# A change to a kernel

A Trainium2 kernel in raw Bass. Each change is traced through the code before it is run; then its result is given, and at the end why.

## The inputs

From the reference program:

~~~python
kernel_name = 'mk_decoder_preln_d1_seqx_r2_241b6b'
~~~

The reference program's inputs, by name, type and shape:

~~~text
x: float32 [8, 224, 512]
ctx_1024: float32 [8, 750, 512]
L0_attn_mask: int32 [2, 1024]
L0_attn_q_w: float32 [512, 512]
L0_attn_q_b: float32 [512]
L0_attn_k_w: float32 [512, 512]
L0_attn_k_b: float32 [512]
L0_attn_v_w: float32 [512, 512]
L0_attn_v_b: float32 [512]
L0_attn_out_w: float32 [512, 512]
L0_attn_out_b: float32 [512]
L0_xattn_Wq: float32 [512, 512]
L0_xattn_bq: float32 [512]
L0_xattn_Wkv: float32 [512, 1024]
L0_xattn_bkv: float32 [1024]
L0_xattn_Wo: float32 [512, 512]
L0_xattn_bo: float32 [512]
L0_ffn_Wr: float32 [8, 512]
L0_ffn_br: float32 [8]
L0_ffn_Wl1: float32 [8, 512, 2048]
L0_ffn_bl1: float32 [8, 2048]
L0_ffn_Wl2: float32 [8, 1024, 512]
L0_ffn_bl2: float32 [8, 512]
L0_ffn_biases_N: float32 [8]
~~~

## The kernel

This version passes the check below. Parts that the changes do not touch are left out, as marked.

~~~python
from contextlib import ExitStack
import numpy as np
import concourse.bass as bass
from concourse import mybir
F32 = mybir.dt.float32
F32R = mybir.dt.float32r
I32 = mybir.dt.int32
U32 = mybir.dt.uint32
ALU = mybir.AluOpType
ACT = mybir.ActivationFunctionType
AX = mybir.AxisListType
P = 128
BANK = 512
B, S, D = 8, 224, 512
CTX = 750
# ... lines 16 to 19 left out
CR = CTX // 6
# ... lines 21 to 77 left out
def opening_phase(nc, sems, *, x, ctx, weights, biases, q, k, v, middle, w_raw, xh, k_lin_out, k_hot_out, q_rows_out, first_qk, first_ctx, first_max, ident):
# ... lines 79 to 81 left out
    TB, OB = 3, 5
# ... lines 83 to 86 left out
    names = ["wq", "wk", "wv"]
    raw_at = {"wq": 0, "wk": 1, "wv": 0, "wo": 1, "m_wk": 0, "m_wv": 1, "m_wq": 0}
    turn_at, prod_at = {}, {}
    def note(table, *key):
        table[key] = len(table)
    BY_ROWS = ("wq", "wk")
    behind = {("wq", 0, 0): [("wq", 2)], ("wq", 0, 1): [("wq", 3), ("wk", 0)], ("wq", 0, 2): [("wk", 1)], ("wq", 0, 3): [("wk", 2)],
              ("wk", 0, 0): [("wk", 3)], ("wk", 0, 1): [("wv", 0), ("wv", 1)], ("wk", 0, 2): [("wv", 2)], ("wk", 0, 3): [("wv", 3)],
              **{("wq", 1, m): [("wo", m)] for m in range(KT)}}
    def scores_at(ch, t):
        return () if ch < CHUNKS - 1 or t < 2 else (2 * t - 4, 2 * t - 3)
    note(turn_at, "wq", 0)
    for kk in range(KT):
        note(turn_at, "h", 0, kk)
    note(turn_at, "wq", 1)
    for ch in range(CHUNKS):
        for n in ("wq", "wk"):
            for m in range(KT):
                note(prod_at, n, ch, m)
                for part in behind.get((n, ch, m), ()):
                    note(turn_at, *part)
        for t in range(TT):
            note(prod_at, "wv", ch, t)
            note(turn_at, "h", ch + 1, t)
            for hh in scores_at(ch, t):
                note(prod_at, "first", hh)
    with Core(nc, sems) as c:
# ... lines 114 to 122 left out
        w_hi = {n: c.sb(f"p_{n}_hi", [P, KT, D], F32R) for n in names}
        w_lo = {n: c.sb(f"p_{n}_lo", [P, KT, D], F32R) for n in names}
        for n in ("wk", "wv", "wo", "wq"):
            key = n if n == "wo" else "m_" + n
            w_hi[key], w_lo[key] = m_hi[n], m_lo[n]
# ... lines 128 to 141 left out
        o_bank = [c.bank(f"p_o_bank{i}") for i in range(OB)]
# ... lines 143 to 162 left out
        o_free = c.sem("p_o_free")
# ... lines 164 to 175 left out
        with nc.Block() as block:
            @block.sync
            def _(sp):
# ... lines 179 to 184 left out
                def store_t(n, ch, m):
                    i = ring_of(n, ch, m) % RING
                    sp.wait_ge(o_free, prod_at[n, ch, m] + 1)
                    sp.sem_inc(turn, 1)
                    for part, tile in enumerate((t_hi, t_lo)):
                        sp.dma_start((q if n == "wq" else k)[m, part, :, N * ch:N * ch + N], as_f32(tile[:, i, :])).then_inc(t_stored[i], DMA)
                def store_v(ch, t):
                    sp.wait_ge(o_free, prod_at["wv", ch, t] + 1)
# ... lines 193 to 206 left out
                sp.dma_start(w_raw[:, raw_at["wq"], 0, :], weights["wq"][0:P, :]).then_inc(w_first_loaded, DMA)
                sp.dma_start(w_raw[:, raw_at["wq"], 1:KT, :], weights["wq"][P:D, :].rearrange("(k p) n -> p k n", p=P)).then_inc(w_loaded["wq"], DMA)
                load_w("wk")
                for j, n in enumerate(("wq", "wk", "m_wk", "m_wq")):
                    sp.dma_start(b_raw[:, j, :], biases[n].rearrange("(m p) -> p m", p=P),
                                 allow_slow_non_contiguous=True).then_inc(bias_loaded, DMA)
                sp.dma_start(v_bias[:, :], biases["wv"].partition_broadcast(P)).then_inc(bias_loaded, DMA)
                load_w_behind("wv", "wq")
                for ch in range(CHUNKS):
                    for m in range(KT):
                        store_t("wq", ch, m)
# ... lines 218 to 223 left out
                    if ch == 0:
                        load_w_behind("m_wk", "wv")
# ... lines 226 to 239 left out
            def _(pool):
# ... lines 241 to 286 left out
            def _(pe):
# ... lines 288 to 300 left out
                def bank_for_products(*key):
                    n = prod_at[key]
                    if n >= OB:
                        pe.wait_ge(o_free, n - OB + 1)
                    return o_bank[n % OB]
                def turn_w(n, part):
                    if (n, part) == ("wq", 0):
                        pe.wait_ge(w_first_loaded, DMA)
                    elif part == 0 or (n, part) == ("wq", 1):
# ... lines 310 to 329 left out
                def project(n, ch, m):
                    bank = bank_for_products(n, ch, m)
                    splits = None
                    if m == 0 and n == "wq":
                        splits = [turn_at["h", ch, kk] + 1 for kk in range(KT)]
                    elif ch == 0 and n in BY_ROWS:
                        pe.wait_ge(t_split, turn_at[n, m] + 1)
                    elif ch == 0 and m == 0:
                        splits = [turn_at[n, kk] + 1 for kk in range(KT)]
                    i = ch % 2
                    if n == "wv":
                        cols = slice(QR * m, QR * m + QR)
                        products(bank[0:QR, :], [(hT_hi[:, i, kk, cols], hT_lo[:, i, kk, cols], w_hi[n][:, kk, :], w_lo[n][:, kk, :])
                                                 for kk in range(KT)], splits).then_inc(o_ready, 1)
                    else:
                        cols = slice(P * m, P * m + P)
                        products(bank[:, 0:N], [(w_hi[n][:, kk, cols], w_lo[n][:, kk, cols], hT_hi[:, i, kk, :], hT_lo[:, i, kk, :])
                                                for kk in range(KT)], splits).then_inc(o_ready, 1)
                turn_w("wq", 0)
                for kk in range(KT):
                    turn_h(0, kk)
                turn_w("wq", 1)
                def first_scores(hh):
                    bank = bank_for_products("first", hh)
                    if hh == 0:
                        pe.wait_ge(first_loaded, 6 * DMA)
                    rows = slice(0, 3 * DH)
                    for t in range(2):
                        last = pe.matmul(bank[0:QR, S * t:S * t + S], first_qk[0][rows, hh, QR * t:QR * t + QR], first_qk[1][rows, hh, :],
                                         start=(t == 0), stop=True, skip_group_check=True)
                    last.then_inc(o_ready, 1)
                for ch in range(CHUNKS):
                    for n in ("wq", "wk"):
                        for m in range(KT):
                            project(n, ch, m)
                            for part in behind.get((n, ch, m), ()):
                                turn_w(*part)
                    for t in range(TT):
                        project("wv", ch, t)
                        if ch + 1 < CHUNKS:
                            turn_h(ch + 1, t)
                        else:
# ... lines 372 to 377 stand in the diff
                    n = turn_at[key]
                    act.wait_ge(t_ready, n + 1)
                    act.activation(hi, t_bank[n % TB][:, 0:width], ACT.Copy, scale=scale).then_inc(thi_ready, 1)
                def weight_hi(n, part):
                    at = turn_at[n, part]
                    out = w_hi[n][:, :, P * part:P * part + P] if n in BY_ROWS else w_hi[n][:, part:part + 1, :]
                    act.wait_ge(t_ready, at + 1)
                    act.activation(out, t_bank[at % TB][:, :].rearrange("p (k n) -> p k n", k=KT if n in BY_ROWS else 1),
                                   ACT.Copy, scale=QSCALE if n == "wq" else 1.0).then_inc(thi_ready, 1)
                def hidden_hi(ch, kk):
                    turned(("h", ch, kk), hT_hi[:, ch % 2, kk, :], N)
                def middle_hi(n, kk):
                    act.wait_ge(w_loaded[n], DMA)
                    act.activation(w_hi[n][:, kk, :], w_raw[:, raw_at[n], kk, :], ACT.Copy, scale=QSCALE if n == "m_wq" else 1.0).then_inc(whi_ready[n], 1)
                def root(ch):
                    act.wait_ge(ve_done, ch + 1)
                    act.activation(std[:, :], veps[:, :], ACT.Sqrt).then_inc(std_done, 1)
                def block_hi(n, ch, m):
                    u, at = prod_at[n, ch, m], ring_of(n, ch, m)
                    if at >= RING:
                        act.wait_ge(t_stored[at % RING], at // RING * 2 * DMA)
                    act.wait_ge(o_ready, u + 1)
                    act.activation(t_hi[:, at % RING, :], o_bank[u % OB][:, 0:N], ACT.Identity, bias=b_col[:, names.index(n), m:m + 1]).then_inc(ohi_ready, 1)
                root(0)
                weight_hi("wq", 0)
                for kk in range(KT):
                    hidden_hi(0, kk)
                weight_hi("wq", 1)
                act.wait_ge(bias_loaded, 5 * DMA)
                for j, (col, scale) in enumerate(((b_col[:, 0, :], QSCALE), (b_col[:, 1, :], 1.0), (m_b_col[:, 0, :], 1.0), (m_b_col[:, 1, :], QSCALE))):
                    act.activation(col, b_raw[:, j, :], ACT.Copy, scale=scale).then_inc(bcol_ready, 1)
                act.wait_ge(bcol_ready, 4)
                for ch in range(CHUNKS):
                    for m in range(KT):
                        for part in behind.get(("wq", ch, m), ()):
                            weight_hi(*part)
                        block_hi("wq", ch, m)
# ... lines 415 to 428 left out
            def _(dve):
# ... lines 430 to 438 left out
                def weight_lo(n, part):
                    at = turn_at[n, part]
                    lo, hi = (w[n][:, :, P * part:P * part + P] if n in BY_ROWS else w[n][:, part:part + 1, :] for w in (w_lo, w_hi))
                    dve.wait_ge(thi_ready, at + 1)
                    dve.scalar_tensor_tensor(lo, t_bank[at % TB][:, :].rearrange("p (k n) -> p k n", k=KT if n in BY_ROWS else 1),
                                             QSCALE if n == "wq" else 1.0, as_f32(hi), ALU.mult, ALU.subtract).then_inc(t_split, 1)
                def hidden_lo(ch, kk):
                    turned_lo(("h", ch, kk), hT_lo[:, ch % 2, kk, :], hT_hi[:, ch % 2, kk, :], N)
                def middle_lo(n, kk):
                    dve.wait_ge(whi_ready[n], kk + 1)
                    dve.scalar_tensor_tensor(w_lo[n][:, kk, :], w_raw[:, raw_at[n], kk, :], QSCALE if n == "m_wq" else 1.0, as_f32(w_hi[n][:, kk, :]),
# ... lines 450 to 471 left out
                def block_lo(n, ch, m):
                    u, at = prod_at[n, ch, m], ring_of(n, ch, m)
                    dve.wait_ge(ohi_ready, at + 1)
                    dve.scalar_tensor_tensor(t_lo[:, at % RING, :], o_bank[u % OB][:, 0:N], b_col[:, names.index(n), m:m + 1], as_f32(t_hi[:, at % RING, :]),
                                             ALU.add, ALU.subtract).then_inc(o_free, 1)
                def key_rows(part):
# ... lines 478 to 483 left out
                    elif part == 1:
# ... lines 485 to 488 left out
                    elif part == 2:
                        row_then(dve.tensor_scalar(grid[:, :], grid[:, :], has_key[:, :], slopes[:, :], ALU.mult, ALU.mult))
                    elif part == 3:
# ... lines 492 to 495 left out
                def value_rows(ch, t):
                    u, at = prod_at["wv", ch, t], TT * ch + t
# ... lines 498 to 500 left out
                    dve.tensor_tensor(v_sb[:, at % VR, :], o_bank[u % OB][0:QR, :], v_bias[0:QR, :], ALU.add).then_inc(o_free, 1)
                def first_maximum(hh):
                    u = prod_at["first", hh]
                    dve.wait_ge(o_ready, u + 1)
                    dve.tensor_reduce(first_max[:, :, hh], o_bank[u % OB][0:QR, 0:2 * S].rearrange("p (t k) -> p t k", t=2), AX.X, ALU.max).then_inc(o_free, 1)
                moments(0)
                hidden(0)
                weight_lo("wq", 0)
                for kk in range(KT):
                    hidden_lo(0, kk)
                weight_lo("wq", 1)
                dve.wait_ge(bias_loaded, 5 * DMA)
                dve.wait_ge(bcol_ready, 4)
                for ch in range(CHUNKS):
                    for m in range(KT):
                        for part in behind.get(("wq", ch, m), ()):
                            weight_lo(*part)
                        block_lo("wq", ch, m)
# ... lines 519 to 540 left out
def constants(nc, sems, ident):
    cleared = sems.enter_context(nc.semaphore("const_cleared"))
    with nc.Block() as block:
        @block.gpsimd
        def _(pool):
# ... lines 546 to 560 left out
def middle_phase(nc, sems, *, x, ctx, middle, biases, q1, k1, v1, k2, v2, q2, x1, k_lin, k_hot, q_rows, first, second, part_max, row_max, ident):
# ... lines 562 to 570 left out
    SLOTS = 3
    RING, VR = 3, 2
    NK = S // QR
    KA = 3 * DH
    KB = KA + 4
    LIN = CTX - 2 * CR
    rows2 = "(t p) d -> p t d"
    v_parts = len(row_parts(CR))
    w_hi, w_lo, c_in, b_col = middle
# ... lines 580 to 590 left out
    turn_at, prod_at = {}, {}
    def note(table, *key):
        table[key] = len(table)
    for s in range(STEPS):
        for hh in range(4):
            if unit_at(s, hh) is not None:
                c, m = unit_of(unit_at(s, hh))
                note(prod_at, "ctx", c, m)
# ... lines 599 to 602 left out
            if hh == 3:
                b = s // 4 - 1
                if b >= 0 and s % 4 == 0:
                    for t in range(2):
                        note(prod_at, "out", b, t)
                if b >= 0 and s % 4 == 2:
                    for m in range(KT):
                        note(prod_at, "q", b, m)
            for kk in blocks_at(s, hh):
                note(turn_at, "h", s // 4 - 1, kk)
    for n in late_units[0:2]:
        note(prod_at, "ctx", *unit_of(n))
    for t in range(2):
        note(prod_at, "out", B - 1, t)
    for n in late_units[2:5]:
        note(prod_at, "ctx", *unit_of(n))
    for kk in range(KT):
        note(turn_at, "h", B - 1, kk)
    for m in range(KT):
        note(prod_at, "q", B - 1, m)
    turns = list(turn_at)
    split_at = {key: n for n, key in enumerate(key for key in turns if key[0] != "max")}
    hi_at = {key: n for n, key in enumerate(key for key in prod_at if key[0] == "q" or (key[0] == "ctx" and key[2] < KT))}
    with Core(nc, sems, clears=True) as c:
# ... lines 627 to 636 left out
        k_st = c.sb("m_k_st", [KB, SLOTS, 4, S], F32R)
        q_at = [step_parts(first)[0]] + [q_st[:, s % SLOTS, :, :] for s in range(STEPS - 1)]
        k_at = [step_parts(first)[1]] + [k_st[:, s % SLOTS, :, :] for s in range(STEPS - 1)]
# ... lines 640 to 659 left out
        or_bank = c.bank("m_or_bank")
        t_bank = [c.bank(f"m_t_bank{i}") for i in range(2)]
        o_bank = [c.bank(f"m_o_bank{i}") for i in range(2)]
        cross_bank = [s_bank, *st_bank]
        cross_parts = [first_parts(first), first_parts(second)]
        cross_ready = c.sem("m_cross_ready")
        cross_done = c.sem("m_cross_done")
# ... lines 667 to 680 left out
        o_free = c.sem("m_o_free")
# ... lines 682 to 703 left out
        with nc.Block() as block:
            @block.sync
            def _(sp):
# ... lines 707 to 723 left out
                def store_unit(n):
                    ch, m = unit_of(n)
                    sp.wait_ge(o_free, prod_at["ctx", ch, m] + 1)
# ... lines 727 to 736 left out
                def store_x1(b):
                    sp.wait_ge(o_free, prod_at["out", b, 1] + 1)
                    sp.sem_inc(turn, 1)
                    sp.dma_start(x1[S * b:S * b + S, :].rearrange(rows2, p=QR), x_new[:, :, :]).then_inc(x1_stored, DMA)
                def store_q(b):
                    for m in range(KT):
                        sp.wait_ge(o_free, prod_at["q", b, m] + 1)
# ... lines 744 to 757 left out
                sp.dma_start(v_bias[:, :], biases["wv"].partition_broadcast(P)).then_inc(bias_loaded, DMA)
                load_v(1)
                sp.dma_start(out_bias[:, :], biases["wo"].partition_broadcast(P)).then_inc(bias_loaded, DMA)
                for s in range(STEPS):
# ... lines 762 to 775 left out
                    if s == STEPS - 2:
                        sp.wait_ge(o_ready, prod_at["ctx", CHUNKS - 2, CU - 1] + 1)
# ... lines 778 to 798 left out
            def _(pool):
# ... lines 800 to 815 left out
                def split_o(s):
                    g = s % GROUPS
                    pool.wait_ge(of_ready, s + 1)
                    if s >= GROUPS and g == 0:
                        pool.wait_ge(o_ready, prod_at["out", s // GROUPS - 1, 1] + 1)
# ... lines 821 to 860 left out
            def _(pe):
# ... lines 862 to 878 left out
                def bank_for_products(*key):
                    n = prod_at[key]
                    if n >= 2:
                        pe.wait_ge(o_free, n - 1)
                    return o_bank[n % 2]
# ... lines 884 to 904 left out
                def project_ctx(n):
# ... lines 906 to 909 left out
                    if m < KT:
                        cols = slice(P * m, P * m + P)
                        products(bank[:, 0:CN], [(w_hi["wk"][:, kk, cols], w_lo["wk"][:, kk, cols], cT_hi[i][:, kk, :], cT_lo[i][:, kk, :])
                                                 for kk in range(KT)], splits).then_inc(o_ready, 1)
                    else:
                        cols = slice(CR * (m - KT), CR * (m - KT) + CR)
                        products(bank[0:CR, :], [(cT_hi[i][:, kk, cols], cT_lo[i][:, kk, cols], w_hi["wv"][:, kk, :], w_lo["wv"][:, kk, :])
# ... lines 917 to 919 left out
                def project_out(b):
                    pe.wait_ge(osplit_ready, (b + 1) * GROUPS)
                    for t in range(2):
                        bank = bank_for_products("out", b, t)
                        cols = slice(QR * t, QR * t + QR)
                        products(bank[0:QR, :], [(o_split[:, 0, g, cols], o_split[:, 1, g, cols], w_hi["wo"][:, g, :], w_lo["wo"][:, g, :])
                                                 for g in range(GROUPS)]).then_inc(o_ready, 1)
                def project_q(b):
                    for m in range(KT):
# ... lines 929 to 931 left out
                        products(bank[:, 0:S], [(w_hi["wq"][:, kk, cols], w_lo["wq"][:, kk, cols], hT_hi[:, kk, :], hT_lo[:, kk, :])
# ... lines 933 to 954 left out
                def values(s):
# ... lines 956 to 962 left out
                    for t in range(NK):
                        for hh in range(4):
                            pe.matmul(or_bank[DH * hh:DH * hh + DH, 0:S], v_sb[:, i, t, DH * hh:DH * hh + DH], prob[:, hh, t, :],
                                      start=(t == 0), stop=(t == NK - 1), skip_group_check=True)
                    pe.wait_ge(sum_done, 4 * (s + 1))
                    for hh in range(4):
                        last = pe.matmul(or_bank[DH * hh:DH * hh + DH, S:2 * S], ones[:, :], prob_sum[:, hh, :],
                                         start=False, stop=True, skip_group_check=True)
                    last.then_inc(pv_done, 1)
                def cross_scores(n):
# ... lines 973 to 978 left out
                    if n >= 3:
                        pe.wait_ge(cross_done, n - 2)
                    pe.matmul(cross_bank[n % 3][0:QR, 0:LIN], part_q[0:KA + 4, hh, QR * t:QR * t + QR], part_k[0:KA + 4, hh, 0:LIN],
# ... lines 982 to 998 left out
                            turn_max(s)
                            if s + 1 < STEPS:
                                first_scores(s + 1, 0)
                            values(s - 1)
                        if hh == 3:
                            if s >= 4 and s % 4 == 0:
                                project_out(s // 4 - 1)
                            if s >= 4 and s % 4 == 2:
                                project_q(s // 4 - 1)
                        if blocks_at(s, hh):
                            turn_h(s // 4 - 1, blocks_at(s, hh))
                        second_scores(s, hh)
                        if s + 1 < STEPS and hh < 3:
                            first_scores(s + 1, hh + 1)
                project_ctx(late_units[0])
                values(STEPS - 1)
                cross_scores(0)
                project_ctx(late_units[1])
                for n in range(1, 4):
                    cross_scores(n)
                project_out(B - 1)
                cross_scores(4)
                project_ctx(late_units[2])
                cross_scores(5)
                cross_scores(6)
                project_ctx(late_units[3])
                cross_scores(7)
                cross_scores(8)
                turn_h(B - 1, (0, 1))
                cross_scores(9)
                cross_scores(10)
                project_ctx(late_units[4])
                turn_h(B - 1, (2, 3))
                cross_scores(11)
                cross_scores(12)
# ... lines 1034 to 1039 stand in the diff
                    n = turn_at[key]
                    act.wait_ge(t_ready, n + 1)
                    act.activation(hi, t_bank[n % 2][:, 0:width], ACT.Copy).then_inc(thi_ready, 1)
                def minus_max(s):
                    n = turn_at["max", s]
                    act.wait_ge(t_ready, n + 1)
                    act.activation(q_at[s][KA:KB, :, :], t_bank[n % 2][0:4, 0:S].unsqueeze(1).broadcast_to([4, 4, S]),
                                   ACT.Copy, scale=-1.0).then_inc(nm_ready, 1)
                def exp(s, hh):
                    n = 4 * s + hh
                    act.wait_ge(st_ready, n + 1)
                    act.activation(prob[:, hh, :, :], st_bank[n % 2][0:QR, 0:NK * S].rearrange("p (t q) -> p t q", t=NK), ACT.Exp).then_inc(exp_done, 1)
                def keys_hi(n):
                    ch, m = unit_of(n)
                    if m < KT:
                        u, kk = prod_at["ctx", ch, m], ch * KT + m
                        if kk >= RING:
                            act.wait_ge(k_stored[kk % RING], kk // RING * 2 * DMA)
                        act.wait_ge(o_ready, u + 1)
                        act.activation(kt_hi[:, kk % RING, :], o_bank[u % 2][:, 0:CN], ACT.Identity, bias=b_col[:, 0, m:m + 1]).then_inc(ohi_ready, 1)
                    elif ch + 1 < CHUNKS:
                        turned(("ctx", ch + 1, m - KT), cT_hi[(ch + 1) % 2][:, m - KT, :], CN)
                def queries_hi(b):
                    for m in range(KT):
                        u = prod_at["q", b, m]
                        if b:
                            act.wait_ge(q_stored[m], b * 2 * DMA)
                        act.wait_ge(o_ready, u + 1)
                        act.activation(qt_hi[:, m, :], o_bank[u % 2][:, 0:S], ACT.Identity, bias=b_col[:, 1, m:m + 1]).then_inc(ohi_ready, 1)
                def root(b):
                    act.wait_ge(ag_done, 2 * (b + 1))
                    act.activation(std[:, :], mv[:, :, 1], ACT.Sqrt, bias=eps[:, :]).then_inc(std_done, 1)
                def hidden_hi(b, blocks):
                    for kk in blocks:
                        turned(("h", b, kk), hT_hi[:, kk, :], S)
                def last_rows(s):
                    for hh in range(4):
                        last = act.activation(k_at[s][KA:KB, hh, :], k_const[KA:KB, :], ACT.Identity, bias=head_row[KA:KB, hh:hh + 1])
                    last.then_inc(kstack_ready, 1)
                act.activation(std[:, 0:1], b_col[0:QR, 0, 0:1], ACT.Exp)
                act.wait_ge(const_ready, 3)
                last_rows(0)
                for s in range(STEPS):
# ... lines 1083 to 1091 stand in the diff
                        if hh == 3:
                            if s >= 4 and s % 4 == 2:
                                queries_hi(s // 4 - 1)
                        hidden_hi(s // 4 - 1, blocks_at(s, hh))
                        exp(s, hh)
                keys_hi(late_units[0])
                root(B - 1)
                hidden_hi(B - 1, range(KT))
                queries_hi(B - 1)
            @block.vector
            def _(dve):
                def turned_lo(key, lo, hi, width):
                    n = turn_at[key]
                    dve.wait_ge(thi_ready, split_at[key] + 1)
                    dve.tensor_tensor(lo, t_bank[n % 2][:, 0:width], as_f32(hi), ALU.subtract).then_inc(t_split, 1)
                def unit_done(n):
                    ch, m = unit_of(n)
                    u = prod_at["ctx", ch, m]
                    if m < KT:
                        i = (ch * KT + m) % RING
                        dve.wait_ge(ohi_ready, hi_at["ctx", ch, m] + 1)
                        dve.scalar_tensor_tensor(kt_lo[:, i, :], o_bank[u % 2][:, 0:CN], b_col[:, 0, m:m + 1], as_f32(kt_hi[:, i, :]),
                                                 ALU.add, ALU.subtract).then_inc(o_free, 1)
                    else:
                        vv = ch * CT + m - KT
                        if vv >= VR:
                            dve.wait_ge(cv_stored[vv % VR], vv // VR * v_parts * DMA)
                        dve.wait_ge(o_ready, u + 1)
                        dve.tensor_tensor(cv[:, vv % VR, :], o_bank[u % 2][0:CR, :], v_bias[0:CR, :], ALU.add).then_inc(o_free, 1)
                        if ch + 1 < CHUNKS:
                            kk, j = m - KT, (ch + 1) % 2
                            turned_lo(("ctx", ch + 1, kk), cT_lo[j][:, kk, :], cT_hi[j][:, kk, :], CN)
                def maximum(s, hh):
                    dve.wait_ge(s_ready, 4 * (s - 1) + hh + 1)
                    dve.tensor_reduce(row_max[:, :, hh], s_bank[0:QR, 0:2 * S].rearrange("p (t k) -> p t k", t=2), AX.X, ALU.max).then_inc(max_done, 1)
                def normalise(s):
# ... lines 1128 to 1130 left out
                    dve.reciprocal(o_f[:, :], or_bank[:, S:2 * S]).then_inc(rinv_ready, 1)
                    dve.wait_ge(rinv_ready, s + 1)
                    dve.tensor_tensor(o_f[:, :], or_bank[:, 0:S], o_f[:, :], ALU.mult).then_inc(of_ready, 1)
                def residual(b):
# ... lines 1135 to 1137 left out
                    for t in range(2):
                        u = prod_at["out", b, t]
                        dve.wait_ge(o_ready, u + 1)
                        dve.tensor_tensor(x_new[:, t, :], o_bank[u % 2][0:QR, :], xh[:, t, :], ALU.add).then_inc(o_free, 1)
                def moments(b):
                    dve.wait_ge(o_free, prod_at["out", b, 1] + 1)
# ... lines 1144 to 1157 left out
                def queries_lo(b):
                    for m in range(KT):
                        u = prod_at["q", b, m]
                        dve.wait_ge(ohi_ready, hi_at["q", b, m] + 1)
                        dve.scalar_tensor_tensor(qt_lo[:, m, :], o_bank[u % 2][:, 0:S], b_col[:, 1, m:m + 1], as_f32(qt_hi[:, m, :]),
                                                 ALU.add, ALU.subtract).then_inc(o_free, 1)
                def cross_maximum(n):
                    dve.wait_ge(cross_ready, n + 1)
                    dve.tensor_reduce(part_max[:, n // 8, n % 8 // 2, n % 2, 0:1], cross_bank[n % 3][0:QR, 0:LIN], AX.X, ALU.max).then_inc(cross_done, 1)
# ... lines 1167 to 1215 left out
def cross_phase(nc, sems, *, q, k, v, x1, k_lin, k_hot, q_rows, first, second, third, w_out, b_out, w_route, b_route, choice_bias, x2, h_out, own_rows, first_h, routing, places, experts, signals, part_max, w1, w2, ident):
    NK, RP = CTX // CR, 3
    LIN = (NK - 2) * CR
    FAR = CTX - LIN
    KQ = 3 * DH
    KD = KQ + 4
    KB = KD + 4
    SLOTS = GROUPS
# ... lines 1224 to 1226 left out
    z, pick, mask, before = routing
# ... lines 1228 to 1240 left out
    for hh in range(4):
# ... lines 1242 to 1244 left out
        for hh in range(4):
# ... lines 1246 to 1268 left out
    with Core(nc, sems) as c:
# ... lines 1270 to 1272 left out
        k_st = [k0, k1, k2, c.sb("a_k_st3", [KB, 4, CTX], F32R)]
# ... lines 1274 to 1330 left out
        w_hi = c.sb("a_w_hi", [P, KT, D], F32R)
# ... lines 1332 to 1334 left out
        or_bank = [c.bank(f"a_or_bank{i}") for i in range(2)]
# ... lines 1336 to 1385 left out
        with nc.Block() as block:
            @block.sync
            def _(sp):
                def load_qk(s):
# ... lines 1390 to 1393 left out
                    for r, (q_part, k_part) in enumerate(zip(QUERY_PARTS, KEY_PARTS)):
# ... lines 1395 to 1397 left out
                        sp.dma_start(as_f32(k_st[i][rows, :, :]), k[g, k_part, :, CTX * b:CTX * b + CTX]
# ... lines 1399 to 1415 left out
                def load_rows(i):
                    sp.dma_start(as_f32(k_st[i][KQ:KD, :, :]), k_lin[i].rearrange("h r c -> r h c")).then_inc(rows_loaded[i], DMA)
                    sp.dma_start(as_f32(k_st[i][KD:KB, :, :]), k_hot).then_inc(rows_loaded[i], DMA)
                    sp.dma_start(as_f32(q_st[i][KQ:KD, :, :]), q_rows).then_inc(rows_loaded[i], DMA)
# ... lines 1420 to 1442 left out
                for s in range(2, STEPS):
# ... lines 1444 to 1446 left out
                    elif s + SLOTS == STEPS:
# ... lines 1448 to 1474 left out
            def _(pool):
# ... lines 1476 to 1480 left out
                def load_x(b):
# ... lines 1482 to 1485 left out
                    elif b:
# ... lines 1487 to 1564 left out
                            store_entries(0, *STORED[s])
                    else:
                        if s + 1 < STEPS - 1:
                            sums(s + 1)
                        if s in STORED:
                            store_entries(0, *STORED[s])
                        if s == STEPS - 3:
                            store_entries(1, 0, 2)
                        if s == STEPS - 2:
                            store_entries(1, 2, 8)
                        if 0 < s < STEPS - 1:
                            split_o(s - 1)
                    if s == 2:
                        load_x(0)
                    if s == 4:
                        pool.wait_ge(bias_loaded, DMA)
                        add_out_bias(0)
                        load_x(1)
                    if batch_at(s, 2) is not None and batch_at(s, 2) + 2 < B:
                        load_x(batch_at(s, 2) + 2)
                    if batch_at(s, 1) is not None and batch_at(s, 1) + 2 < B:
                        add_out_bias(batch_at(s, 1) + 1)
                pool.drain()
                pool.wait_ge(h_stored, FIRST_TILES // 2 * DMA)
                for st in range(2):
                    fetch(st)
            @block.tensor
            def _(pe):
                def s_next(*key):
                    n = s_at[key]
                    if n >= SB:
                        pe.wait_ge(s_free, n - SB + 1)
                    return s_bank[n % SB]
                def st_next(*key):
                    n = st_at[key]
# ... lines 1600 to 1605 stand in the diff
                    if hh == 0 and n == 0:
                        uses = s // SLOTS if i < LOADED else s // SLOTS + 1
                        if uses:
# ... lines 1609 to 1619 stand in the diff
                        units = [(t * FAR, t, LIN, CTX) for t in range(2)]
                    for col, t, k0, k1 in units:
                        last = pe.matmul(bank[0:QR, col:col + k1 - k0], q_st[i][0:KD, hh, QR * t:QR * t + QR], k_st[i][0:KD, hh, k0:k1],
                                         start=(col == 0), stop=(n < 2), skip_group_check=True)
                    if n == 2:
                        last = pe.matmul(bank[0:QR, FAR - QR:FAR + QR], d_hi[0:QR, hd, 0:QR], rel_q[:, :, :].rearrange("p t n -> p (t n)"),
                                         start=False, stop=True, skip_group_check=True)
                    last.then_inc(s_ready, 1)
# ... lines 1628 to 1640 stand in the diff
                        last = pe.matmul(bank[0:CR, S * e:S * e + S], k_st[i][:, hh, CR * t:CR * t + CR], q_st[i][:, hh, :],
                                         start=(e == 0), stop=not far, skip_group_check=True)
                    if far:
                        out, r = bank[0:CR, QR:QR + S], rel_k[:, :, :].rearrange("p t n -> p (t n)")
                        last = pe.matmul(out, d_hi[0:CR, hd, 0:CR], r, start=False, stop=(hd % 2 == 1), skip_group_check=True)
                        if hd % 2 == 0:
# ... lines 1647 to 1656 stand in the diff
                def values(s):
                    i, w = s % SLOTS, s % 2
                    bank = or_bank[w]
                    pe.wait_ge(st_free, st_at["s", s, 3, 1] + 1)
                    pe.wait_ge(v_loaded[i], (s // SLOTS + 1) * (v_parts * DMA))
                    if s >= 2:
                        pe.wait_ge(of_ready, s - 1)
                    for t in range(NK):
                        if t == 4:
                            pe.wait_ge(st_free, st_at["s", s, 3, 2] + 1)
                        for hh in range(4):
                            pe.matmul(bank[DH * hh:DH * hh + DH, 0:S], v_sb[:, i, t, DH * hh:DH * hh + DH], prob[w][:, hh, t, :],
                                      start=(t == 0), stop=(t == NK - 1), skip_group_check=True)
                    if s + 2 < STEPS:
                        turn_max(s + 2)
                    pe.wait_ge(sum_done, sums_before(s + 1))
                    if s == 0:
                        pe.wait_ge(const_ready, 1)
                    if s < STORING:
                        tiles = [(part_sum, 0), (part_sum, 1)]
                    elif s < STEPS - 1:
                        tiles = [(prob, 4), (prob, 5), (part_sum, 0), (part_sum, 1)]
                    else:
                        tiles = [(prob, t) for t in range(NK)]
                    for weights, t in tiles:
                        for hh in range(4):
                            last = pe.matmul(bank[DH * hh:DH * hh + DH, S:2 * S], ones[:, :], weights[w][:, hh, t, :],
                                             start=False, stop=((weights, t) == tiles[-1]), skip_group_check=True)
                    last.then_inc(pv_done, 1)
                def project_out(b, t, g0=0, g1=GROUPS):
                    pe.wait_ge(osplit_ready, GROUPS * b + g1)
                    if b == 0 and t == 0:
                        pe.wait_ge(w_ready, KT)
                    bank = s_next("out", b, t) if g0 == 0 else s_bank[s_at["out", b, t] % SB]
                    cols = slice(QR * t, QR * t + QR)
                    for g in range(g0, g1):
                        pe.matmul(bank[0:QR, :], o_split[:, 0, g, cols], w_hi[:, g, :], start=(g == 0), stop=False)
                        pe.matmul(bank[0:QR, :], o_split[:, 0, g, cols], w_lo[:, g, :], start=False, stop=False)
                        last = pe.matmul(bank[0:QR, :], o_split[:, 1, g, cols], w_hi[:, g, :], start=False, stop=(g == GROUPS - 1))
                    if g1 == GROUPS:
                        last.then_inc(s_ready, 1)
                def ranks(s):
# ... lines 1699 to 1702 left out
                    bank = s_next("rank", s)
# ... lines 1704 to 1706 left out
                def turn_h(b):
                    pe.wait_ge(h_ready, 2 * (b + 1))
                    for half in range(2):
                        bank = st_next("h", b, half)
# ... lines 1711 to 1715 left out
                def turn_wr():
                    pe.wait_ge(wr_loaded, DMA)
                    bank = st_next("wr")
# ... lines 1719 to 1721 left out
                def route(b):
# ... lines 1723 to 1725 left out
                    bank = s_next("route", b)
                    for t in range(2):
                        for kk in range(KT):
                            last = pe.matmul(bank[0:QR, EXPERTS * t:EXPERTS * t + EXPERTS], hT[:, kk // 2, kk % 2, QR * t:QR * t + QR], wr_T[:, kk, :],
                                             start=(kk == 0), stop=(kk == KT - 1))
                    last.then_inc(s_ready, 1)
                for hh in range(4):
                    first_scores(0, hh, RP - 1)
                turn_max(0)
                for s in range(-1, STEPS):
                    for hh in range(4):
                        for n in range(RP):
                            if s + 1 < STEPS:
                                second_scores(s + 1, hh, n)
                            if s + 2 < STEPS and n in first_units(s + 2):
                                first_scores(s + 2, hh, n)
                        if s == 2 and hh == 3:
                            turn_wr()
                        if hh % 2 == 0 and batch_at(s, 1) is not None:
                            project_out(batch_at(s, 1), hh // 2)
                        if hh == 3 and batch_at(s, 2) is not None:
                            turn_h(batch_at(s, 2))
                        if hh == 0 and batch_at(s, 3) is not None:
                            route(batch_at(s, 3))
                        if s in GOES and hh == RANKED[s]:
                            ranks(s)
                    if s >= 0:
                        values(s)
                    else:
                        turn_max(1)
                project_out(B - 1, 0, 0, GROUPS - 1)
                project_out(B - 1, 1, 0, GROUPS - 2)
                project_out(B - 1, 0, GROUPS - 1, GROUPS)
                project_out(B - 1, 1, GROUPS - 2, GROUPS)
                pe.wait_ge(of_ready, STEPS)
                pe.wait_ge(row_loaded[0], DMA)
# ... lines 1762 to 1769 stand in the diff
                    n = st_at["max", s]
                    act.wait_ge(st_ready, n + 1)
                    act.activation(q_st[s % SLOTS][KQ:KB, :, :], st_bank[n % SB][0:8, 0:S].unsqueeze(1).broadcast_to([8, 4, S]),
                                   ACT.Copy, scale=-1.0).then_inc(st_free, 1)
                def exp(s, hh, u):
                    n = st_at["s", s, hh, u]
                    if s >= 2 and hh == 0 and u == 0:
                        act.wait_ge(pv_done, s - 1)
                    act.wait_ge(st_ready, n + 1)
                    act.activation(prob[s % 2][:, hh, 2 * u:2 * u + 2, :], st_bank[n % SB][0:CR, 0:2 * S].rearrange("p (e q) -> p e q", e=2),
                                   ACT.Exp).then_inc(st_free, 1)
                def hidden_copy(b):
                    for half in range(2):
                        n = st_at["h", b, half]
                        act.wait_ge(st_ready, n + 1)
                        act.activation(hT[:, half, :, :], st_bank[n % SB][:, 0:2 * S].rearrange("p (j q) -> p j q", j=2), ACT.Copy).then_inc(st_free, 1)
                def root(b):
                    act.wait_ge(ag_done, 2 * (b + 1))
                    act.activation(std[:, :], mv[:, :, 1], ACT.Sqrt, bias=eps[:, :]).then_inc(std_done, 1)
                    if b < B - 1:
                        act.activation(one[:, :], eps[:, :], ACT.Exp)
                def score_exp(s):
                    t0, t1 = GOES[s]
                    act.wait_ge(exp_in, 1 if t0 == 0 else 2)
                    act.activation(e[:, 0:t1 - t0, :], zs[:, 0:t1 - t0, :], ACT.Exp).then_inc(exp_out, 1)
                def diagonals(g, heads=range(4)):
                    if g:
                        act.wait_ge(dlo_ready, 2 * g)
                    for hd in (4 * g + hh for hh in heads):
                        if hd % 2 == 0:
                            act.activation(d_f[:, hd % 4 // 2, :], ident[:, :], ACT.Copy, scale=-slope(hd))
                        act.activation(d_hi[:, hd, :], ident[:, :], ACT.Copy, scale=-slope(hd)).then_inc(d_ready, 1)
                diagonals(0, (0,))
                act.wait_ge(rel_ready, 1)
                act.activation(rel_q[:, :, :], rel_qf[:, :, :], ACT.Relu).then_inc(rest_ready, 1)
# ... lines 1805 to 1810 left out
                for s in range(-1, STEPS):
                    for hh in range(4):
                        if s == -1 and hh == 1:
                            diagonals(3)
                        if s == 3:
# ... lines 1816 to 1818 left out
                            act.activation(w_hi[:, hh, :], w_raw[:, hh, :], ACT.Copy).then_inc(whi_ready, 1)
# ... lines 1820 to 1847 left out
                act.activation(xT_hi[:, 0, :, :], or_bank[1][:, :].rearrange("p (k n) -> p k n", k=KT), ACT.Copy).then_inc(xhi_ready, 1)
                hidden_copy(B - 1)
            @block.vector
            def _(dve):
# ... lines 1852 to 1860 left out
                def maxima(s, hh):
                    for n in first_units(s):
                        at = s_at["s", s, hh, n]
                        bank = s_bank[at % SB][0:QR, :]
                        if n < 2:
                            out, scores = part_max[:, 1 if s == 1 else 0, hh, n, 0:1], bank[:, 0:LIN]
# ... lines 1867 to 1875 left out
                def normalise(s):
                    bank = or_bank[s % 2]
# ... lines 1878 to 1922 left out
                def choose(b0, b1, part):
# ... lines 1924 to 1932 left out
                    elif part == 1:
# ... lines 1934 to 1936 left out
                    elif part == 2:
# ... lines 1938 to 1941 left out
                    elif part == 3:
# ... lines 1943 to 1947 left out
                def slots(s, part):
# ... lines 1949 to 1962 left out
                    elif part == 1:
# ... lines 1964 to 1966 left out
                    elif part == 2:
# ... lines 1968 to 1972 left out
                    elif part == 3:
# ... lines 1974 to 1978 left out
                def weights(s, part):
# ... lines 1980 to 1988 left out
                    elif part in (1, 2):
# ... lines 1990 to 2006 left out
                for s in range(-1, STEPS):
                    for hh in range(4):
                        if s == 3:
                            dve.wait_ge(whi_ready, hh + 1)
                            dve.tensor_tensor(w_lo[:, hh, :], w_raw[:, hh, :], as_f32(w_hi[:, hh, :]), ALU.subtract).then_inc(w_ready, 1)
# ... lines 2012 to 2091 left out
                dve.tensor_tensor(xT_lo[:, 0, :, :], or_bank[1][:, :].rearrange("p (k n) -> p k n", k=KT), as_f32(xT_hi[:, 0, :, :]), ALU.subtract).then_inc(t_free, 1)
# ... lines 2093 to 2096 left out
def moe_phase(nc, sems, *, routing, places, experts, signals, h, w1, w2, b1, b2, ident, out):
# ... lines 2098 to 2100 left out
    z, pick, mask, before = routing
# ... lines 2102 to 2106 left out
    with Core(nc, sems, clears=True) as c:
# ... lines 2108 to 2199 left out
        with nc.Block() as block:
            @block.sync
            def _(sp):
# ... lines 2203 to 2256 left out
            def _(pe):
# ... lines 2258 to 2314 left out
            def _(act):
# ... lines 2316 to 2389 left out
            def _(pool):
# ... lines 2391 to 2472 left out
            def _(dve):
# ... lines 2474 to 2615 left out
def build(nc, d, out):
# ... lines 2617 to 2627 left out
    with Lasting() as sems:
# ... lines 2629 to 2636 left out
        with ExitStack() as three:
# ... lines 2638 to 2643 left out
            first = three.enter_context(nc.sbuf_tensor("first", [P, 2 * KT * D], F32R))
            second = three.enter_context(nc.sbuf_tensor("second", [P, 2 * KT * D], F32R))
            with ExitStack() as both:
                kept = lambda name, shape, dt=F32: both.enter_context(nc.sbuf_tensor(name, shape, dt))
                middle = ({n: kept(f"m_{n}_hi", [P, KT, D], F32R) for n in ("wk", "wv", "wo", "wq")},
                          {n: kept(f"m_{n}_lo", [P, KT, D], F32R) for n in ("wk", "wv", "wo", "wq")},
                          kept("m_c_in", [CR, 4, D]), kept("m_b_col", [P, 2, KT]))
                opening_phase(nc, sems, x=x, ctx=ctx, ident=ident, middle=middle, w_raw=w_raw, xh=xh, q=q1, k=k1, v=v1, first_qk=step_parts(first), first_ctx=chunk_parts(second), first_max=row_max, k_lin_out=k_lin, k_hot_out=k_hot, q_rows_out=q_rows,
                              weights={"wq": d[a + "q_w"], "wk": d[a + "k_w"], "wv": d[a + "v_w"], "wo": d[a + "out_w"],
                                       "m_wk": d[c + "Wkv"][:, 0:D], "m_wv": d[c + "Wkv"][:, D:2 * D], "m_wq": d[c + "Wq"]},
                              biases={"wq": d[a + "q_b"], "wk": d[a + "k_b"], "wv": d[a + "v_b"], "m_wk": d[c + "bkv"][0:D], "m_wq": d[c + "bq"]})
                middle_phase(nc, sems, x=x, ctx=ctx, ident=ident, middle=middle, q1=q1, k1=k1, v1=v1, k2=k2, v2=v2, q2=q2, x1=x1,
                             part_max=part_max, row_max=row_max, k_lin=k_lin, k_hot=k_hot, q_rows=q_rows, first=first, second=second,
                             biases={"wv": d[c + "bkv"][D:2 * D], "wo": d[a + "out_b"]})
# ... lines 2658 to 2683 left out
def kernel(**inputs):
# ... lines 2685 to 2688 left out
    order = np.concatenate([np.arange(key, key + n) for _, n, key, _ in KEY_RUNS])
# ... lines 2690 to 2695 left out
~~~

## The check

Each version is built for the chip and then run in the instruction-level simulator with its race detector on. The run must end, and the outputs must be finite and agree with the reference within bounds. A version can fail by a data race, a semaphore race, a deadlock, NaN or inf, wrong values, a read of memory that it has not written, or a refusal by the build. The simulator fills memory that was never written with NaN and refuses most reads of bytes that still belong to an earlier tile.

## Change 1, to the kernel above

~~~diff
--- before.py
+++ after.py
@@ -372,6 +372,10 @@
                             turn_ctx(t)
                         for hh in scores_at(ch, t):
                             first_scores(hh)
+                n = len(prod_at)
+                pe.wait_ge(o_free, n - OB + 1)
+                for _ in range(8):
+                    pe.matmul(o_bank[n % OB][:, :], w_hi["wv"][:, 0, 0:P], w_hi["wv"][:, 0, :], start=True, stop=True)
             @block.scalar
             def _(act):
                 def turned(key, hi, width, scale=1.0):
@@ -1034,6 +1038,9 @@
                 project_q(B - 1)
                 for n in range(13, 16):
                     cross_scores(n)
+                pe.wait_ge(cross_done, 14)
+                for _ in range(10):
+                    pe.matmul(cross_bank[16 % 3][:, :], w_hi["wq"][:, 0, 0:P], w_hi["wq"][:, 0, :], start=True, stop=True)
             @block.scalar
             def _(act):
                 def turned(key, hi, width):
@@ -1083,9 +1090,11 @@
                     for hh in range(4):
                         if s == 0 and hh:
                             last_rows(hh)
+                        if s < 2 and hh == 0:
+                            minus_max(s)
                         if unit_at(s, hh) is not None:
                             keys_hi(unit_at(s, hh))
-                        if hh == 0:
+                        if s > 1 and hh == 0:
                             minus_max(s)
                         if hh == 0 and s >= 4 and s % 4 == 1:
                             root(s // 4 - 1)
@@ -1600,6 +1609,12 @@
                     if n >= SB:
                         pe.wait_ge(st_free, n - SB + 1)
                     return st_bank[n % SB]
+                def keep_clock(bank, n):
+                    for _ in range(n):
+                        pe.matmul(bank[:, :], w_hi[:, 0, 0:P], w_hi[:, 0, :], start=True, stop=True)
+                def keep_clock_early(bank, n, s):
+                    for _ in range(n):
+                        pe.matmul(bank[:, 0:LIN], k_st[s][0:KD, 0, 0:P], k_st[s][0:KD, 0, 0:LIN], start=True, stop=True)
                 def first_scores(s, hh, n):
                     i = s % SLOTS
                     hd = i * 4 + hh
@@ -1609,11 +1624,13 @@
                             pe.wait_ge(qk_loaded[i], uses * (6 * DMA))
                         if LOADED <= s < SLOTS:
                             pe.wait_ge(rows_loaded[s], 3 * DMA)
+                    bank = s_next("s", s, hh, n)
                     if s == 0 and n == 2:
+                        if hh == 0:
+                            keep_clock_early(bank, 4, 0)
                         pe.wait_ge(rest_ready, 1)
                     if s < SLOTS and n == 2:
                         pe.wait_ge(d_ready, hd + 1)
-                    bank = s_next("s", s, hh, n)
                     if n < 2:
                         units = [(0, n, 0, LIN)]
                     else:
@@ -1628,13 +1645,15 @@
                 def second_scores(s, hh, u):
                     i = s % SLOTS
                     hd = i * 4 + hh
+                    bank = st_next("s", s, hh, u)
                     if hh == 0 and u == 0:
+                        if s < 2:
+                            keep_clock_early(bank, 3, s)
                         pe.wait_ge(st_free, st_at["max", s] + 1)
                     if s == 0 and u == RP - 1:
                         pe.wait_ge(rest_ready, 2)
                     if s < SLOTS and u == RP - 1 and hd % 2 == 0:
                         pe.wait_ge(dlo_ready, hd // 2 + 1)
-                    bank = st_next("s", s, hh, u)
                     far = u == RP - 1
                     for e in range(2):
                         t = 2 * u + e
@@ -1647,10 +1666,14 @@
                             last = pe.matmul(out, d_lo[0:CR, hd // 2, 0:CR], r, start=False, stop=True, skip_group_check=True)
                     last.then_inc(st_ready, 1)
                 def turn_max(s):
+                    bank = st_next("max", s)
+                    if s < 2:
+                        keep_clock_early(bank, 6 - 3 * s, s)
+                    elif s == 31:
+                        keep_clock(bank, 4)
                     pe.wait_ge(max_ready, s + 1)
                     if s == 0:
                         pe.wait_ge(rel_ready, 3)
-                    bank = st_next("max", s)
                     for t in range(2):
                         last = pe.transpose(bank[0:8, QR * t:QR * t + QR], row_max[:, t, :], ident[0:QR, 0:QR])
                     last.then_inc(st_ready, 1)
@@ -1762,8 +1785,10 @@
                 for kk in range(KT):
                     last = pe.transpose(or_bank[1][:, P * kk:P * kk + P], rows[:, 0, P * kk:P * kk + P], ident[:, :])
                 last.then_inc(t_ready, 1)
+                keep_clock(or_bank[0], 10)
                 turn_h(B - 1)
                 route(B - 1)
+                keep_clock(or_bank[0], 8)
             @block.scalar
             def _(act):
                 def query_rows(s):
~~~

### Trace

1. The hunks, in order.
 - Opening, tensor queue: `n = len(prod_at)`, a wait on `o_free`, eight matmuls into `o_bank[n % OB]` reading `w_hi["wv"]`.
 - Middle, tensor queue: wait `cross_done` 14, ten matmuls into `cross_bank[1]` reading `w_hi["wq"]`.
 - Middle, scalar queue: for s = 0 and 1, `minus_max(s)` moves ahead of `keys_hi`.
 - Cross: new helpers `keep_clock` (reads `w_hi`) and `keep_clock_early` (reads `k_st[s]`).
 - `first_scores`: `s_next` moves above two waits, with four filler matmuls at s=0, hh=0, n=2.
 - `second_scores`: `st_next` moves up, with three fillers for s<2.
 - `turn_max`: `st_next` moves up, with 6, 3 or 4 fillers at s = 0, 1, 31.
 - Tail: 10 and 8 fillers into `or_bank[0]`.

2. Opening bank. Product j uses bank j % 5. With n one past the last product, the bank was last used by product n-5. `pe.wait_ge(o_free, n - OB + 1)` needs n-4 increments. The printed increments come from `block_lo`, `value_rows` and `first_maximum`, all on the vector queue, which is strict FIFO, so n-4 of them cover products 0 to n-5. Does the scalar engine still read that bank? `block_hi` reads it before `ohi_ready`, and `block_lo` waits on that. The threshold is below the total of n, so the wait ends. `n` was already a local loop variable of that function, and `project` takes its own.

3. Opening operands. `w_hi["wv"]` has shape [P, KT, D] in F32R. The stationary operand is 128 columns and the moving one 512, so the output is one 2 KiB bank. Part 0 was written under that name by `weight_hi("wv", 0)`, and `project("wv", ...)` read it after `splits`. All products are emitted before the fillers, so the bytes are written.

4. Middle bank. The scores 1, 4, 7, 10, 13 use bank 16 % 3 = 1. `cross_maximum(n)` increments `cross_done` once each, so 14 means maxima 0 to 13 have read. Scores 14 and 15 go to banks 2 and 0, while the fillers go to bank 1. Is this bank also a step's `st_bank[0]`? It is, and the last `exp` on it precedes the score that took it over. Sixteen maxima exist in all, and none needs anything after this wait. `w_hi["wq"]` was just read by `project_q(B - 1)`.

5. Scalar reorder at s=0. `minus_max(0)` waits for `t_ready` of turn ("max", 0). Could the tensor queue need `keys_hi` of the first unit before it turns? Product 0 takes a bank with no wait, since `if n >= 2` is false, and row maxima for step 0 come from the opening's `first_max=row_max`. The first unit is a key unit: chunk 0 was prepared through `first_ctx`. The printed lines show no dependence of turn_max(0) on `ohi_ready`.

6. Scalar reorder at s=1. The turn needs the maxima `maximum(1, 0..3)`, belonging to step 0 slots, whose `unit_done` calls use `keys_hi` calls also in step 0. A product at slot (1,0) with index u waits `o_free` for u-1, that is products up to u-2, which earlier slots emitted. If that unit were a value unit with a context turn, would the two turn banks knot? Turn n needs turn n-2 released, never n-1, so the max turn does not depend on a context turn adjacent to it. The `split_at` count leaves out "max" keys, so `thi_ready` keeps its numbering; `nm_ready` keeps its own order too. The full loop lines of the tensor and vector queues are left out, so the rest stays unseen. The target `q_at[1]` is slot 0 of `q_st`, whose first use this is.

7. Moved waits in the cross phase. In `first_scores`, the waits are now `s_free`, then `rest_ready`, then `d_ready`; previously `s_free` came last. The tensor queue increments nothing between them in either version, so the same set of conditions gates the real matmul. The same holds for `st_next` in `second_scores` and `turn_max`: `st_free`, then `max_ready` and `rel_ready`. The fillers carry no increment, so no count shifts.

8. Early operands. `k_st[0]` is read before any wait. Is it loaded? The initial `first_scores(0, hh, RP - 1)` has n=2, skipping the `qk_loaded` wait under `n == 0`, and already reads rows 0:KD. Columns 0:LIN of head 0 were read in the middle phase through `part_k[0:KA + 4, hh, 0:LIN]`, for `first` and `second`. KA + 4 = 100 = KD. So slots 0 and 1 hold these bytes, and rows KD:KB, written separately, are not touched. For s=1 the fillers sit in `turn_max(1)` and `second_scores(1, 0, 0)`, before the real matmuls of step 1, which any later load into slot 1 must await. The moving width is 750 - 250 = 500, and K = 100 is legal.

9. Early banks. `st_next("max", 0)` is use 0 and needs no wait; later ones wait for use n-SB if `n >= SB`. The fillers write 128 partitions while the real output has 112, 125 or 8. Could rows beyond the real output meet a reader? The previous use is wholly released, and the next reader waits for the real matmul, which completes after the fillers because matmuls complete in program order.

10. Accumulation bits. The fillers set bits on columns 0:500. The Trainium skill's PSUM page says a `first_mm` write clears the bits of the whole bank over the written quadrants. `start=(col == 0)` and `start=(e == 0)` do so first; 112 and 125 rows round to four quadrants. The following `start=False` blocks at column 250 or S then overwrite. The real sums are clean.

11. `turn_max(31)`. It is called inside `values(29)`. `w_hi` was written at s=3 and `project_out(0, 0)` waited `w_ready` for KT. The accumulation open at that moment is in `or_bank[1]`, while the fillers write an `st_bank`: another bank, so that sum keeps its bits.

12. Tail banks. `or_bank[0]` last served step 30. `pe.wait_ge(of_ready, STEPS)` stands before the final transposes, so `normalise(30)` has finished. The transposes and both `xT` copies use `or_bank[1]`. The split `project_out` calls have closed their groups. Their results lie in `s_bank`. Fillers there touch nobody's data.

13. Ends of blocks. The fillers at three ends signal nobody, and the next phase reuses their SBUF and PSUM. Ordering then rests on the Block's closing synchronisation, whose definition is not printed. The Trainium skill says a drain waits for full idleness; whether one is placed there is not visible. This is the remaining doubt, and no printed line shows a fault from it.

14. Weighing. The riskiest new access is the unsignalled filler write at block ends; inside the blocks the riskiest is the write into `or_bank[0]`, closed by `pe.wait_ge(of_ready, STEPS)`. Bank waits, operand contents, accumulation bits and counts all close. The forecast is that the version passes, with a small chance of a race across a block boundary or a hang from the hidden middle loop.

Verdict before the run: it passes the check (chance of passing: 88 in 100).

### Result

The version passed the check. It also gave the right result on a Trainium2 chip.

## Why change 1 passed

A near version failed with a data race:

~~~text
RaceCondition: Single-core race (core 0)
WRITE(first) without proper synchronization with prior op READ(first) which is PE instruction #3754, but this WRITE is only synchronized with PE instructions through #3748. The current op is SDMA packets on HWDGE queue of SP (qSPDynamicHW) engines 0,1,2,3,4,5,6,7,8,9,10,11,12,13,14,15 (#629 on engine 0).
Prior Instruction I-10439 :  PE Matmult out=[dt.float32@a_st_bank1_set:[[512, 128], [1, 500]]] in=[dt.float32r@first_set+896:[[4096, 100], [1, 500]], dt.float32r@first_set+896:[[4096, 100], [1, 128]]] start_tensor_calc=True stop_tensor_calc=True tile_size=(128, 128) tile_position=(0, 0) 
[cut]
~~~

From that version to this one:

~~~diff
--- before.py
+++ after.py
@@ -1613,7 +1613,7 @@
                     for _ in range(n):
                         pe.matmul(bank[:, :], w_hi[:, 0, 0:P], w_hi[:, 0, :], start=True, stop=True)
-                def keep_clock_early(bank, n):
+                def keep_clock_early(bank, n, s):
                     for _ in range(n):
-                        pe.matmul(bank[:, 0:LIN], k_st[0][0:KD, 0, 0:P], k_st[0][0:KD, 0, 0:LIN], start=True, stop=True)
+                        pe.matmul(bank[:, 0:LIN], k_st[s][0:KD, 0, 0:P], k_st[s][0:KD, 0, 0:LIN], start=True, stop=True)
                 def first_scores(s, hh, n):
                     i = s % SLOTS
@@ -1628,5 +1628,5 @@
                     if s == 0 and n == 2:
                         if hh == 0:
-                            keep_clock_early(bank, 4)
+                            keep_clock_early(bank, 4, 0)
                         pe.wait_ge(rest_ready, 1)
                     if s < SLOTS and n == 2:
@@ -1649,5 +1649,5 @@
                     if hh == 0 and u == 0:
                         if s < 2:
-                            keep_clock_early(bank, 3)
+                            keep_clock_early(bank, 3, s)
                         pe.wait_ge(st_free, st_at["max", s] + 1)
                     if s == 0 and u == RP - 1:
@@ -1669,5 +1669,5 @@
                     bank = st_next("max", s)
                     if s < 2:
-                        keep_clock_early(bank, 6 - 3 * s)
+                        keep_clock_early(bank, 6 - 3 * s, s)
                     elif s == 31:
                         keep_clock(bank, 4)
~~~

The easiest place to break is the filler operand for step 1. Fillers carry no increment, so a load that refills the slot they read is ordered after them only through a later PE instruction that it waits for.

In this version `keep_clock_early(bank, 6 - 3 * s, s)` and `keep_clock_early(bank, 3, s)` read `k_st[s]`. For s=1 that is slot 1, and real step-1 matmuls reading the slot follow in the PE queue. By the Trainium skill's tensor engine page, matmuls complete in program order, so a load that waits for those covers the fillers.

The near version read `k_st[0]` for s=1 too. All step-0 scores are issued before `turn_max(1)`, the last of them in the s=-1 round, so a refill of slot 0 that waited for them missed the later fillers. The message shows this: an SP-queue DMA WRITE(first), synchronized through PE #3748, against READ(first) by #3754, 100 partitions by 500 columns. The bank, `a_st_bank1`, points likely to `turn_max(1)`: max 0 and twelve step-0 units put it at use 13, which is bank 1 for two or three banks. The refill's own wait is left out.

The rule comes from the message: a DMA's write must be synchronized with the earlier PE read of the same bytes.

The trace in hindsight. The forecast was right. Step 8 decided it: the s=1 fillers sit "before the real matmuls of step 1, which any later load into slot 1 must await". The load's wait is left out, so that was inferred; the near version's message supports it. Step 14 ranked other accesses as riskiest and did not name this one.

One phrase of step 8 is too broad: the `first_scores(1, ...)` matmuls are issued in the s=-1 round, before `turn_max(1)`, and only the `second_scores(1, ...)` matmuls follow the fillers, so the load must wait for one of those. Steps 4, 5, 6 and 13 rested partly on left-out lines: the takeover of the score bank, the first unit's kind, the turn-bank waits and the block's closing synchronisation. The simulator pass settles these doubts for the checker. The correct chip result shows that the run ended with right values, but does not prove ordering in every timing.

To carry over. When unsignalled filler matmuls are added, check that each reads a buffer whose next refill waits for a PE matmul, transpose or drain issued after the filler, trip by trip, not merely that the buffer is loaded.
